# A change to a kernel

A Trainium2 kernel in raw Bass. Each change is traced through the code before it is run; then its result is given, and at the end why.

## The inputs

From the reference program:

~~~python
kernel_name = 'mk_flamingo_gated_d2_seqx_r4_c03db0'
~~~

The reference program's inputs, by name, type and shape:

~~~text
x: float32 [4, 512, 512]
ctx_1024: float32 [4, 512, 256]
g_xattn: float32 [2]
g_ffn: float32 [2]
L0_xattn_in_proj_w: float32 [512, 256]
L0_xattn_conv_w: float32 [512, 4]
L0_xattn_conv_b: float32 [512]
L0_xattn_x_proj_w: float32 [48, 512]
L0_xattn_dt_proj_w: float32 [512, 16]
L0_xattn_dt_proj_b: float32 [512]
L0_xattn_A_log: float32 [512, 16]
L0_xattn_D: float32 [512]
L0_ffn_gate_w: float32 [512, 8]
L0_ffn_w1: float32 [8, 512, 256]
L0_ffn_b1: float32 [8, 256]
L0_ffn_w2: float32 [8, 256, 512]
L0_ffn_b2: float32 [8, 512]
L0_ffn_shared_w1: float32 [512, 512]
L0_ffn_shared_b1: float32 [512]
L0_ffn_shared_w2: float32 [512, 512]
L0_ffn_shared_b2: float32 [512]
L1_xattn_Wq: float32 [128, 256]
L1_xattn_bq: float32 [128]
L1_xattn_Wk: float32 [128, 256]
L1_xattn_bk: float32 [128]
L1_ffn_W1: float32 [2048, 512]
L1_ffn_W2: float32 [512, 2048]
L1_ffn_W3: float32 [2048, 512]
~~~

## The kernel

This version passes the check below. Parts that the changes do not touch are left out, as marked.

~~~python
import itertools
from contextlib import ExitStack
import concourse.bass as bass
from concourse import mybir
F32 = mybir.dt.float32
F16 = mybir.dt.float16
U32 = mybir.dt.uint32
ALU = mybir.AluOpType
ACT = mybir.ActivationFunctionType
AX_X = mybir.AxisListType.X
P = 128
B, L, D = 4, 512, 512
# ... lines 13 to 15 left out
H = 2048
ET, LT, DT, CT = DI // P, L // P, D // P, C // P
HT = (NE * HE + SH) // P
GR = HT // 2
FT = H // P
TT = B * LT
RT = 2 * TT + NE - 1
WS = 64.0
EPS = 1e-5
SLOTS = 8
def scan_block(nc, w, x, ctx_t, x1, xn_rows, b_rows, kept, shared):
# ... lines 27 to 32 left out
    with ExitStack() as stack:
        def sb(name, shape, dt=F32):
            return stack.enter_context(nc.sbuf_tensor("s_" + name, shape, dt))
        def sem(name):
            return stack.enter_context(nc.semaphore("scan_" + name))
# ... lines 38 to 51 left out
        xn = sb("xn", [P, LT, D])
# ... lines 53 to 226 left out
        def _(pool):
            def rstd_of(b):
                pool.wait_ge(stat_done, STATS * (b + 1))
                nc.gpsimd.tensor_scalar(var_eps[:], squares[:], 1.0 / D, EPS, ALU.mult, ALU.add).then_inc(var_done, 1)
# ... lines 231 to 233 left out
                nc.gpsimd.tensor_tensor(shift[:], neg_mean[:], rstd[:], ALU.mult).then_inc(rstd_done, 1)
            def ahead_rstd():
                pool.wait_ge(shared.first_stat, STATS)
                nc.gpsimd.tensor_scalar(ahead[:, 3], ahead[:, 2], 1.0 / D, EPS, ALU.mult, ALU.add).then_inc(shared.first_rstd, 1)
# ... lines 238 to 240 left out
                nc.gpsimd.tensor_tensor(ahead[:, 5], ahead[:, 1], ahead[:, 4], ALU.mult).then_inc(shared.first_rstd, 1)
            def lost_of(b, tiles):
                pool.wait_ge(soft, ET + 2 * b)
                for e in tiles:
                    nc.gpsimd.tensor_tensor(delta[b % 2][:, e, :], sp_y[:, e, :], delta[b % 2][:, e, :], ALU.subtract)\
# ... lines 246 to 256 left out
            def du_of(b, tiles):
                pool.wait_ge(drive_done, unit(b - 1, 0, 0))
                for e in tiles:
                    pool.wait_ge(delta_done, ET * b + e + 1)
                    nc.gpsimd.tensor_tensor(du[b % 2][:, e, :], delta[b % 2][:, e, :], u[:, e, :], ALU.mult).then_inc(du_done, 1)
            def mul_of(b, i):
                pool.wait_ge(sz_done, 2 * (b + 1))
                pool.wait_ge(add_done, added(b, NS - 1, i))
                nc.gpsimd.tensor_tensor(sz[:, i, :], acc[b % 2][:, i, :], sz[:, i, :], ALU.mult).then_inc(mul_done, 1)
            def drive_of(b, n, j):
# ... lines 267 to 271 left out
                nc.gpsimd.tensor_tensor(drive[:, k % RING], du[b % 2][:, 2 * j:2 * j + 2, :],
                                        b_all[:, n, :].unsqueeze(1).broadcast_to([P, 2, L]), ALU.mult).then_inc(drive_done, 1)
# ... lines 274 to 307 left out
        def _(act):
# ... lines 309 to 319 left out
            def proj_of(b):
# ... lines 321 to 324 left out
                nc.scalar.activation(proj[:], work[0][0:64, :], ACT.Copy).then_inc(proj_done, 1)
            def c_of(b):
                act.wait_ge(xproj_done, 2 * b + 2)
                nc.scalar.activation(c_col[:, b % 2], work[1][:, 0:LT * 64].rearrange("p (t c) -> p t c", t=LT), ACT.Copy)\
                    .then_inc(c_done, 1)
            def sum_of(b, tiles):
# ... lines 331 to 334 left out
                for i in tiles:
                    nc.scalar.activation(xn[:, i, :], xs[:, b % 2, i, :], ACT.Copy, accum_out=total[:, i:i + 1]).then_inc(stat_done, 1)
            def mean_of(b):
# ... lines 338 to 340 left out
                nc.scalar.mul(neg_mean[:], total[:], -1.0 / D).then_inc(stat_done, 1)
# ... lines 342 to 347 left out
            def norm_of(b, tiles):
# ... lines 349 to 351 left out
                for i in tiles:
                    nc.scalar.activation(xn[:, i, :], xs[:, b % 2, i, :], ACT.Identity, bias=shift[:, i:i + 1],
                                         scale=rstd[:, i:i + 1]).then_inc(xn_done, 1)
            def ahead_sum(i):
# ... lines 356 to 358 left out
                nc.scalar.activation(shared.xn[:, 0, i, :], kept.x0[:, i, :], ACT.Copy, accum_out=ahead[:, 0, i:i + 1])\
                    .then_inc(shared.first_stat, 1)
            def ahead_mean():
                act.wait_ge(shared.first_stat, LT)
                nc.scalar.mul(ahead[:, 1], ahead[:, 0], -1.0 / D).then_inc(shared.first_stat, 1)
# ... lines 364 to 367 left out
            def ahead_norm(i):
                act.wait_ge(shared.first_rstd, 3)
                nc.scalar.activation(shared.xn[:, 0, i, :], kept.x0[:, i, :], ACT.Identity, bias=ahead[:, 5, i:i + 1],
                                     scale=ahead[:, 4, i:i + 1]).then_inc(shared.first_xn, 1)
# ... lines 372 to 388 left out
            def exp_of(b):
                act.wait_ge(abs_done, ET * (b + 1))
                nc.scalar.activation(sp_y[:], sp_y[:], ACT.Exp, scale=-1.0).then_inc(exp_done, 1)
# ... lines 392 to 404 left out
            def first_exp():
                for e in range(ET):
# ... lines 407 to 410 left out
                    nc.scalar.activation(sp_y[:, e, :], sp_y[:, e, :], ACT.Exp, scale=-1.0).then_inc(exp_done, 1)
            def skip_of(b):
# ... lines 413 to 415 left out
                for e in range(ET):
                    nc.scalar.activation(sp_y[:, e, :], u[:, e, :], ACT.Copy, scale=cols[:, 2, e:e + 1])\
                        .then_inc(skip_done, 1)
            def init_of(b, i):
# ... lines 420 to 423 left out
                nc.scalar.activation(acc[b % 2][:, i, :], turned[g % 2][:], ACT.Copy).then_inc(init_done, 1)
            def scaled_of(b, n):
                if n == 0:
                    act.wait_ge(delta_done, ET * B)
                for i in range(ADDED, LT):
# ... lines 429 to 432 left out
                    nc.scalar.activation(scaled[:, n % 2, i - ADDED, :], turned[g % 2][:], ACT.Copy,
                                         scale=c_col[:, b % 2, i, 48 + n:49 + n]).then_inc(scaled_done, 1)
            def z_of(b, i):
# ... lines 436 to 439 left out
                nc.scalar.activation(sz[:, i, :], turned[g % 2][:], ACT.Copy).then_inc(z_done, 1)
# ... lines 441 to 444 left out
            def decay_of(b, n, j):
# ... lines 446 to 450 left out
                for h in (0, 1):
                    e = 2 * j + h
                    nc.scalar.activation(decay[k % 2][:, h, 1:], delta[b % 2][:, e, 1:], ACT.Exp, scale=a_neg[:, e, n:n + 1])\
                        .then_inc(decay_done, 1)
            for e in range(ET):
                act.wait_ge(inproj_done, e + 1)
                nc.scalar.activation(x_pad[:, e, TAPS - 1:], decay[e // 2][:, e % 2, :], ACT.Copy).then_inc(x_pad_done, 1)
# ... lines 458 to 543 left out
        def _(dve):
            def first_rounded(e):
                dve.wait_ge(exp_done, e + 1)
                nc.vector.tensor_scalar(delta[0][:, e, :], sp_y[:, e, :], 1.0, 1.0, ALU.add, ALU.subtract).then_inc(soft, 1)
# ... lines 548 to 551 left out
            def first_lost(e):
                dve.wait_ge(soft, e + 1)
                nc.vector.tensor_tensor(delta[0][:, e, :], sp_y[:, e, :], delta[0][:, e, :], ALU.subtract).then_inc(lost_done, 1)
# ... lines 555 to 558 left out
            def first_delta(tiles):
# ... lines 560 to 563 left out
                for e in tiles:
                    dve.wait_ge(delta_done, e + 1)
                    nc.vector.tensor_tensor(du[0][:, e, :], delta[0][:, e, :], u[:, e, :], ALU.mult).then_inc(du_done, 1)
            def scan_of(b, n, j):
# ... lines 568 to 576 left out
                nc.vector.tensor_tensor_scan(dst, by, add, 0.0, ALU.mult, ALU.add).then_inc(scan_done, 1)
            def add_of(b, n, tiles):
                if n == 0 and tiles[0] == 0:
                    dve.wait_ge(c_done, b + 1)
                for i in tiles:
# ... lines 582 to 587 left out
                    nc.vector.scalar_tensor_tensor(acc[b % 2][:, i, :], turned[g % 2][:], c_col[:, b % 2, i, 48 + n:49 + n],
                                                   acc[b % 2][:, i, :], ALU.mult, ALU.add).then_inc(add_done, 1)
# ... lines 590 to 594 left out
            def x1_of(b, tiles=range(LT)):
                for i in tiles:
                    dve.wait_ge(mul_done, LT * b + i + 1)
                    nc.vector.scalar_tensor_tensor(xs[:, b % 2, i, :], sz[:, i, :], tanh_g[:, 0:1], xs[:, b % 2, i, :],
                                                   ALU.mult, ALU.add).then_inc(x1_done, 1)
            def last_mul(b, tiles):
                dve.wait_ge(sz_done, 2 * (b + 1))
                for i in tiles:
                    dve.wait_ge(add_done, added(b, NS - 1, i))
                    nc.vector.tensor_tensor(sz[:, i, :], acc[b % 2][:, i, :], sz[:, i, :], ALU.mult).then_inc(mul_done, 1)
            dve.wait_ge(cols_in, 16)
            dve.wait_ge(filled, 4)
            for e in range(ET):
                dve.wait_ge(x_pad_done, e + 1)
                for k in range(TAPS):
                    seen, tap = x_pad[:, e, k:k + L], cols[:, 3 + k, e:e + 1]
                    if k:
                        dve.wait_ge(tap_added, TAPS * e + k)
                        nc.vector.scalar_tensor_tensor(x_conv[:, e, :], seen, tap, x_conv[:, e, :], ALU.mult, ALU.add)\
# ... lines 614 to 617 left out
            for k in range(TAPS):
                for c in range(CT):
                    nc.vector.tensor_tensor(w_tap[:, k, c, :], w_in[:, c, :], tap_rows[:, k, :], ALU.mult).then_inc(taps_done, 1)
# ... lines 621 to 777 left out
class Kept:
    EARLY = 8
    def __init__(self, nc, stack):
        def sb(name, shape, dt=F32):
            return stack.enter_context(nc.sbuf_tensor("kept_" + name, shape, dt))
        self.early_in = stack.enter_context(nc.semaphore("kept_early_in"))
        self.x0 = sb("x0", [P, LT, D])
# ... lines 785 to 792 left out
        self.hada, self.b_qk, self.gates = parts[3:]
    def next_stage(self, w):
        return ((self.ctxs, w["ctx_t"][0].rearrange("(c p) l -> p c l", p=P)), (self.w_q, w["w_q"]), (self.w_k, w["w_k"]),
                (self.b_qk[:, 0:1], w["b_q"]), (self.b_qk[:, 1:2], w["b_k"]), (self.hada, w["hadamard"]),
                (self.gates[:, 0:1], w["g_xattn"][1:2].partition_broadcast(P)),
                (self.gates[:, 1:2], w["g_ffn"][1:2].partition_broadcast(P)))
class Shared:
    CONSTS = 12
    def __init__(self, nc, stack, kept):
        def sb(name, shape, dt=F32):
            return stack.enter_context(nc.sbuf_tensor("shared_" + name, shape, dt))
        def sem(name):
            return stack.enter_context(nc.semaphore("shared_" + name))
        self.rest = sb("rest", [P, B - 1, LT, D])
        self.xn = sb("xn", [P, 2, LT, D])
# ... lines 808 to 811 left out
        sizes = (NE * TT, TT, RT, TT, P, P, DT * NE, HT, 2, D)
# ... lines 813 to 831 left out
def moe_block(nc, w, x1s, xn_rows, expert_out, w_mix, kept, shared):
# ... lines 833 to 841 left out
    MIXC = D // 8
    with ExitStack() as stack:
        def sb(name, shape, dt=F32):
            return stack.enter_context(nc.sbuf_tensor("m_" + name, shape, dt))
        def sem(name):
            return stack.enter_context(nc.semaphore("moe_" + name))
# ... lines 848 to 855 left out
        pick16 = sb("pick16", [GR, GR * P], F16)
        gw = sb("gw", [P, 2, DT * NE], F16)
        bd = sb("bd", [GR, 2, D], F16)
        lower16 = sb("lower16", [P, P], F16)
        ones16 = sb("ones16", [P, P], F16)
        up = sb("up", [P, 2, HT, DT, P], F16)
        dn = sb("dn", [P, 2, HT, D], F16)
        xs = [kept.x0, *(xs_rest[:, b] for b in range(B - 1))]
        lane_hot = xn[:, 0].rearrange("p t d -> p (t d)").bitcast(F16).rearrange("p (k q) -> p k q", q=P)
        reached = xn[:, 1].rearrange("p t d -> p (t d)")[:, 0:2 * TT * RT].rearrange("p (k r) -> p k r", r=RT)
        tile_hot = xn[:, 1].rearrange("p t d -> p (t d)").bitcast(F16)[:, 4 * TT * RT:6 * TT * RT].rearrange("p (k r) -> p k r", r=RT)
# ... lines 867 to 870 left out
        xt = sb("xt", [P, 3, 2, DT, L], F16)
# ... lines 872 to 881 left out
        member16 = sb("member16", [P, NE, TT], F16)
        restart = sb("restart", [P, NE, TT])
        upto = sb("upto", [P, NE, TT])
        upto16 = sb("upto16", [P, NE, TT], F16)
# ... lines 886 to 888 left out
        tiles = sb("tiles", [P, NE])
# ... lines 890 to 901 left out
        h16 = sb("h16", [P, 2, 2, L], F16)
# ... lines 903 to 948 left out
        mix_in = sem("mix_in")
# ... lines 950 to 1016 left out
        def _(pool):
            STAGES = 4
            GROUPS = D // MIXC
            def load_mix(c):
                if c:
                    pool.wait_ge(mixed, 2 * STAGES * c)
                pool.dma_start(mix[:, c % 2], w["w_out"][:, :, c * MIXC:(c + 1) * MIXC]).then_inc(mix_in, 16)
            def mix_stage(c, stage):
                if stage == 0:
                    pool.wait_ge(mix_in, 16 * (c + 1))
# ... lines 1027 to 1033 left out
                for half_of, op in ((0, ALU.add), (1, ALU.subtract)):
                    nc.gpsimd.tensor_tensor(dst[:, :, half_of, :], src[:, :, 0, :], src[:, :, 1, :], op).then_inc(mixed, 1)
            def store_mix(c):
                pool.wait_ge(mixed, 2 * STAGES * (c + 1))
                pool.dma_start(w_mix[:, :, c * MIXC:(c + 1) * MIXC], mix[:, c % 2]).then_inc(mix_out, 16)
# ... lines 1039 to 1076 left out
        def _(act):
            def split_up(k):
                j = ORDER[k]
                act.wait_ge(raw_in[k % 2], 32 * (k // 2 + 1))
                nc.scalar.activation(up[:, 0, 2 * j:2 * j + 2].rearrange("p t c q -> p t (c q)"), raw_up[k % 2], ACT.Copy, scale=WS)\
                    .then_inc(split_hi, 1)
            def split_down(k):
                j = ORDER[k]
                nc.scalar.activation(dn[:, 0, 2 * j:2 * j + 2], raw_dn[:, k % 2], ACT.Copy, scale=WS).then_inc(split_hi, 1)
# ... lines 1086 to 1088 left out
            def turn_hi(b):
                for c in range(DT):
# ... lines 1091 to 1093 left out
                    nc.scalar.activation(xt[:, b % 3, 0, c, :], prep[(USES * b + c) % 2][:], ACT.Copy).then_inc(xT_hi, 1)
            def shared_hi(g):
# ... lines 1096 to 1099 left out
                nc.scalar.activation(hid[:, g % 2, :], bank_up[g % 2][:], ACT.Gelu, bias=b_up[:, h:h + 1], scale=1.0 / WS)\
# ... lines 1101 to 1104 left out
                nc.scalar.activation(h16[:, g % 2, 0, :], hid[:, g % 2, :], ACT.Copy).then_inc(hi_done, 1)
# ... lines 1106 to 1110 left out
            nc.scalar.activation(gw[:, 0, :], small[:], ACT.Copy, scale=WS).then_inc(small_hi, 1)
            nc.scalar.activation(bd[:, 0, :], b_down[:], ACT.Copy, scale=WS).then_inc(small_hi, 1)
            nc.scalar.activation(pick16[:], pick, ACT.Copy).then_inc(small_hi, 1)
            nc.scalar.activation(lower16[:], lower[:], ACT.Copy).then_inc(small_hi, 1)
            split(1)
            for g in range(SHARED):
# ... lines 1117 to 1121 left out
                if g == RANK_AFTER + 1:
                    act.wait_ge(diff_done, 1)
                    nc.scalar.activation(e1[:], diff[:], ACT.Exp, scale=1.0 / WS).then_inc(e1_done, 1)
            def rows_split(t, side):
# ... lines 1126 to 1128 left out
                nc.scalar.activation(xt[:, side, 0, :, 0:P], prep[side][:].rearrange("p (c q) -> p c q", q=P), ACT.Copy)\
                    .then_inc(rows_hi, 1)
            def routed(t, ring, n, e):
# ... lines 1132 to 1137 left out
                for m in (0, 1):
                    ins = nc.scalar.activation(hid[:, side, m * P:(m + 1) * P], bank_up[side][:, m * P:(m + 1) * P], ACT.Gelu,
                                               bias=b_up[:, bass.ds(e[1] * 2 + m, 1)], scale=1.0 / WS)
# ... lines 1141 to 1144 left out
                nc.scalar.activation(h16[:, side, 0, 0:2 * P], hid[:, side, 0:2 * P], ACT.Copy).then_inc(e_hi, 1)
# ... lines 1146 to 1151 left out
        def _(dve):
# ... lines 1153 to 1157 left out
            def split_up(k):
                j = ORDER[k]
                dve.wait_ge(split_hi, 2 * k + 1)
                nc.vector.scalar_tensor_tensor(up[:, 1, 2 * j:2 * j + 2].rearrange("p t c q -> p t (c q)"), raw_up[k % 2], WS,
                                               up[:, 0, 2 * j:2 * j + 2].rearrange("p t c q -> p t (c q)"),
                                               ALU.mult, ALU.subtract).then_inc(split_lo, 1)
            def split_down(k):
                j = ORDER[k]
                dve.wait_ge(split_hi, 2 * k + 2)
                nc.vector.scalar_tensor_tensor(dn[:, 1, 2 * j:2 * j + 2], raw_dn[:, k % 2], WS, dn[:, 0, 2 * j:2 * j + 2],
                                               ALU.mult, ALU.subtract).then_inc(split_lo, 1)
# ... lines 1169 to 1180 left out
            def norm_of(b):
# ... lines 1182 to 1187 left out
                for i in range(LT):
                    t = LT * b + i
                    nc.vector.tensor_scalar(xn[:, b % 2, i, :], xs[b][:, i, :], mv[:, t, 0:1], rstd[:, t:t + 1],
                                            ALU.subtract, ALU.mult).then_inc(xn_done, 1)
            def turn_lo(b):
                for c in range(DT):
                    dve.wait_ge(xT_hi, DT * b + c + 1)
                    nc.vector.tensor_tensor(xt[:, b % 3, 1, c, :], prep[(USES * b + c) % 2][:], xt[:, b % 3, 0, c, :], ALU.subtract)\
# ... lines 1196 to 1208 left out
            def members():
                nc.vector.tensor_tensor(diff[:], top[:, :, 1], top[:, :, 0], ALU.subtract).then_inc(diff_done, 1)
# ... lines 1211 to 1217 left out
                link(nc.vector.tensor_tensor_scan(upto[:].rearrange("p e t -> p (e t)"), restart[:].rearrange("p e t -> p (e t)"),
                                                  member[:].rearrange("p e t -> p (e t)"), 0.0, ALU.mult, ALU.add))
                nc.vector.tensor_copy(upto16[:], upto[:]).then_inc(member_done, 1)
            def places():
# ... lines 1222 to 1227 left out
                link(nc.vector.tensor_tensor_scan(ends[:], restart[:, 0:NE, 1], tiles[:], 0.0, ALU.mult, ALU.add))
                link(nc.vector.tensor_tensor(base[:], ends[:], tiles[:], ALU.subtract))
                link(nc.vector.scalar_tensor_tensor(rank[:], over(base[:], 2, [P, NE, TT]), float(P), rank[:], ALU.mult, ALU.add))
                for k in (0, 1):
                    ins = nc.vector.tensor_tensor(place[:, k], chosen[:, k], rank[:], ALU.mult)
# ... lines 1233 to 1240 left out
            def reach():
# ... lines 1242 to 1248 left out
                link(nc.vector.scalar_tensor_tensor(low[:], high[:], float(-P), slots, ALU.mult, ALU.add))
                link(nc.vector.tensor_scalar_add(low[:], low[:], float(P)))
            def tile_of():
                link(nc.vector.tensor_tensor(reached[:, :, 0:RT - 1], reached[:, :, 0:RT - 1], reached[:, :, 1:RT], ALU.subtract))
                for k in (0, 1):
                    rows = slice(TT * k, TT * (k + 1))
                    nc.vector.tensor_tensor(tile_hot[:, rows], reached[:, rows], over(token_no[:], 2, [P, TT, RT]), ALU.mult)\
# ... lines 1256 to 1265 left out
            def token_gates():
# ... lines 1267 to 1269 left out
                link(nc.vector.tensor_tensor(ge[:, 2, :], e1[:], ge[:, 1, :], ALU.mult))
                nc.vector.tensor_scalar_mul(scaled[:], ge[:, 1:3, :], scale_out[:])
            def shared_lo(g):
                dve.wait_ge(hi_done, g + 1)
                nc.vector.tensor_tensor(h16[:, g % 2, 1, :], hid[:, g % 2, :], h16[:, g % 2, 0, :], ALU.subtract).then_inc(h_done, 1)
            def x1s_of(b):
                dve.wait_ge(down_done, ST * (b + 1))
                for i in range(LT):
                    nc.vector.scalar_tensor_tensor(xs[b][:, i, :], bank_out[i][:], scale_out[:], xs[b][:, i, :],
                                                   ALU.mult, ALU.add).then_inc(x1s_done, 1)
# ... lines 1280 to 1284 left out
            link(nc.vector.tensor_scalar_mul(scale_out[:], tanh_g[:, 0:1], 1.0 / WS))
            dve.wait_ge(small_hi, 2)
            nc.vector.scalar_tensor_tensor(gw[:, 1, :], small[:], WS, gw[:, 0, :], ALU.mult, ALU.subtract).then_inc(small_lo, 1)
            nc.vector.scalar_tensor_tensor(bd[:, 1, :], b_down[:], WS, bd[:, 0, :], ALU.mult, ALU.subtract).then_inc(small_lo, 1)
# ... lines 1289 to 1326 left out
            def rows_split(t, side):
                dve.wait_ge(rows_hi, t + 1)
                nc.vector.tensor_tensor(xt[:, side, 1, :, 0:P], prep[side][:].rearrange("p (c q) -> p c q", q=P),
                                        xt[:, side, 0, :, 0:P], ALU.subtract).then_inc(prep_read, 1)
            def y_of(t, side, n, e):
# ... lines 1332 to 1334 left out
                nc.vector.scalar_tensor_tensor(y[:, side, :], bias, WS, bank_out[side][:], ALU.mult, ALU.add).then_inc(out_free, 1)
            def routed(t, ring, n, e):
# ... lines 1337 to 1342 left out
                nc.vector.tensor_tensor(h16[:, side, 1, 0:2 * P], hid[:, side, 0:2 * P], h16[:, side, 0, 0:2 * P], ALU.subtract)\
# ... lines 1344 to 1350 left out
        def _(pe):
# ... lines 1352 to 1362 left out
            def logits(b):
# ... lines 1364 to 1366 left out
                for i in range(LT):
                    n = 0
                    for c in range(DT):
                        for xh, wh in ((0, 0), (0, 1), (1, 0)):
                            mm = nc.tensor.matmul(dst[:, i * NE:(i + 1) * NE], xt[:, b % 3, xh, c, i * P:(i + 1) * P],
# ... lines 1372 to 1389 left out
            def shared_up(g):
# ... lines 1391 to 1397 left out
                for c in range(DT):
                    for wh, xh in ((0, 0), (0, 1), (1, 0)):
                        mm = nc.tensor.matmul(bank_up[g % 2][:], up[:, wh, NE * 2 + g % ST, c, :], xt[:, b % 3, xh, c, :],
# ... lines 1401 to 1403 left out
            def shared_down(g):
                b = g // ST
                if g % ST == 0:
# ... lines 1407 to 1410 left out
                    for i in range(LT):
                        for hl in (0, 1):
                            nc.tensor.matmul(bank_out[i][:], pick16[:, NE * P:(NE + 1) * P], bd[:, hl, :], start=(hl == 0), stop=False)
# ... lines 1414 to 1444 left out
            def up_products(side, e):
                for m in (0, 1):
                    n = 0
                    for c in range(DT):
                        for wh, xh in ((0, 0), (0, 1), (1, 0)):
                            wt = up[:, wh, bass.ds(e * 2 + m, 1), c, :].rearrange("p o q -> p (o q)")
                            yield bank_up[side][:, m * P:(m + 1) * P], wt, xt[:, side, xh, c, 0:P], n == 0, n == 3 * DT - 1
# ... lines 1452 to 1477 left out
                if downs:
                    product(*downs[-1]).then_inc(e_down, 1)
            def last_down(t, side, e):
                pe.wait_ge(e_lo, t + 1)
                pe.wait_ge(out_free, t + 1)
                for args in down_products(side, e):
                    mm = product(*args)
                mm.then_inc(e_down, 1)
            pe.wait_ge(tables_done, 1)
            pe.wait_ge(split_lo, 2 * len(ORDER))
            pe.wait_ge(gelu_done, SHARED)
            rows_turn(0, 0, 0)
            last = tiles_of(pe, routed, mybir.EngineType.PE)
            for t in (RT - 2, RT - 1):
                last_down(t, t % 2, last[t - RT + 2])
def ffn_block(nc, w, ctx_t, x1s, expert_out, w_mix, out, kept):
    FIRST_AT = dict(experts=2, norm2=3, qk=3, energy=4, exp=6, xq=6, probT=8, product=10, norm3=11, xT=13)
# ... lines 1495 to 1501 stand in the diff
            return stack.enter_context(nc.sbuf_tensor("f_" + name, shape, dt))
        def sem(name):
            return stack.enter_context(nc.semaphore("ffn_" + name))
        ident, hada, gates, w_q, w_k, b_qk, ctxs = kept.ident, kept.hada, kept.gates, kept.w_q, kept.w_k, kept.b_qk, kept.ctxs
        where, gate = kept.where, kept.gate
        tanh_g = sb("tanh_g", [P, 2])
        scale_x = sb("scale_x", [P, 1])
# ... lines 1509 to 1515 stand in the diff
        qk = sb("qk", [P, 2, L])
        xs = [kept.x0, sb("xs", [P, LT, D])]
        xn = sb("xn", [P, LT, D])
        stat = sb("stat", [P, LT, 6])
        mv = sb("mv", [P, LT, 2])
        var_eps = sb("var_eps", [P, LT])
        rstd = sb("rstd", [P, LT])
        neg_max = sb("neg_max", [P, LT])
        total = sb("total", [P, LT])
        inv = sb("inv", [P, LT])
        energy = sb("energy", [P, LT, L])
        prob = sb("prob", [P, LT, L])
        probT = sb("probT", [P, 2, LT, L], F16)
# ... lines 1529 to 1534 stand in the diff
        bank_g = stack.enter_context(nc.psum_tensor("ffn_g", [P, 512], F32))
        bank_u = stack.enter_context(nc.psum_tensor("ffn_u", [P, 512], F32))
        prep = [stack.enter_context(nc.psum_tensor(f"ffn_prep{i}", [P, 512], F32)) for i in range(2)]
        bank_out = [stack.enter_context(nc.psum_tensor(f"ffn_out{i}", [P, 512], F32)) for i in range(LT)]
        x_in = [sem("x_in_even"), sem("x_in_odd")]
        ctx_in = sem("ctx_in")
        inv_done = sem("inv_done")
# ... lines 1542 to 1548 stand in the diff
        split_hi = sem("split_hi")
        split_lo = sem("split_lo")
        half_set = sem("half_set")
        tanh_done = sem("tanh_done")
        var_done = sem("var_done")
        rstd_done = sem("rstd_done")
        xn_done = sem("xn_done")
        filled = [sem("filled0"), sem("filled1")]
        qk_done = sem("qk_done")
        max_done = sem("max_done")
        energy_done = sem("energy_done")
        exp_done = sem("exp_done")
        prob_done = sem("prob_done")
        xq_hi = sem("xq_hi")
        xq_done = sem("xq_done")
        probT_hi = sem("probT_hi")
        probT_done = sem("probT_done")
        x3_done = sem("x3_done")
# ... lines 1567 to 1614 left out
            return n + 1 if n < 1 else n + LT
        def mix_bank(t):
            return prep[t % 2]
        def two(t, first):
            return (2 * (t - first), 2 * (t - first) + 1) if first <= t <= first + 1 else ()
        @block.sync
        def _(sp):
            def load(b):
                sp.wait_ge(filled[1], USES * (b - 1) + K // 2 + 1)
                sp.dma_start(ctxs, ctx_t[b].rearrange("(c p) l -> p c l", p=P)).then_inc(ctx_in, 16)
                if b >= 2:
                    sp.wait_ge(out_sent[b % 2], 16 * (b // 2))
                sp.dma_start(xs[b % 2][:], x1s[b].rearrange("(t p) d -> p t d", p=P)).then_inc(x_in[b % 2], 16)
            def raw_of(t):
                if t >= 2:
                    sp.wait_ge(split_hi, 2 * (t - 1))
                    sp.wait_ge(split_lo, 2 * (t - 1))
                sp.dma_start(raw[:, t % 2, 0], w["w_gate"][:, t, :]).then_inc(raw_in[t % 2], 16)
# ... lines 1633 to 1657 stand in the diff
                if b + 1 < B:
                    sp.wait_ge(out_done, LT * (b + 1))
                    sp.dma_start(out[b].rearrange("(t p) d -> p t d", p=P), xs[b % 2][:]).then_inc(out_sent[b % 2], 16)
            for i in range(LT):
                sp.wait_ge(out_done, LT * (B - 1) + i + 1)
                sp.dma_start(out[B - 1, i * P:(i + 1) * P], xs[(B - 1) % 2][:, i, :]).then_inc(out_sent[(B - 1) % 2], 16)
            sp.wait_ge(out_sent[0], 16 * (B // 2))
            sp.wait_ge(out_sent[1], 16 * (B // 2 - 1 + LT))
        @block.gpsimd
        def _(pool):
            nc.gpsimd.memset(half[:], -0.5).then_inc(half_set, 1)
            pool.wait_ge(half_set, 1)
            for n in range(2 * B):
                if n % 2 == 0:
                    b = n // 2
                    if b:
                        full(pool, XT + 3, b - 1)
                        pool.wait_ge(x3_done, LT * b)
                    for i in range(LT):
                        t = LT * b + i
                        for k, dst in enumerate((xn, second)):
                            pool.indirect_dma_start(dst[:, i, :], None, expert_out.rearrange("t p d -> (t p) d"),
                                                    bass.IndirectOffsetOnAxis(where[:, k, t:t + 1], 0)).then_inc(y_in[i], 16)
                if n == 1:
                    for i in range(LT):
                        pool.wait_ge(var_done, i + 2)
                        nc.gpsimd.tensor_tensor(rstd[:, i:i + 1], var_eps[:, i:i + 1], half[:, i:i + 1], ALU.pow).then_inc(rstd_done, 1)
                else:
                    pool.wait_ge(var_done, norms(n))
                    nc.gpsimd.tensor_tensor(rstd[:], var_eps[:], half[:], ALU.pow).then_inc(rstd_done, 1)
        @block.scalar
        def _(act):
            def split(t):
# ... lines 1691 to 1696 stand in the diff
                    nc.scalar.activation(wo[:, 0, t, :], mix_bank(t)[:], ACT.Copy, scale=MIX).then_inc(mix_hi, 1)
            def qk_of(b):
                if b:
                    full(act, ENERGY + 3, b - 1)
                full(act, Q, b)
                nc.scalar.activation(qk[:, 0, :], bank(Q, b)[:], ACT.Identity, bias=b_qk[:, 0:1]).then_inc(qk_done, 1)
                full(act, K, b)
                nc.scalar.activation(qk[:, 1, :], bank(K, b)[:], ACT.Identity, bias=b_qk[:, 1:2]).then_inc(qk_done, 1)
            def copy_energy(b, tiles):
                for i in tiles:
                    full(act, ENERGY + i, b)
                    if b >= 2 and i == 0:
                        act.wait_ge(exp_done, LT * b)
                    nc.scalar.activation(energy[:, i, :], bank(ENERGY + i, b)[:], ACT.Copy).then_inc(energy_done, 1)
            def exp_of(b):
                for i in range(LT):
                    act.wait_ge(max_done, LT * b + i + 1)
                    if b and i == 0:
# ... lines 1715 to 1717 left out
            def normalise_first():
                for i in range(LT):
                    act.wait_ge(inv_done, i + 1)
                    nc.scalar.activation(prob[:, i, :], prob[:, i, :], ACT.Copy, scale=inv[:, i:i + 1]).then_inc(prob_done, 1)
            def copy_xq(b, tiles):
                for c in tiles:
# ... lines 1724 to 1726 left out
                    nc.scalar.activation(xq[:, 0, c, :], bank(XQ + c, b)[:], ACT.Copy).then_inc(xq_hi, 1)
            def copy_probT(b, tiles):
                for c in tiles:
                    full(act, PROBT + c, b)
                    if b and c == 0:
                        act.wait_ge(x3_done, LT * b)
                    nc.scalar.activation(probT[:, 0, c, :], bank(PROBT + c, b)[:], ACT.Copy, scale=PROBS).then_inc(probT_hi, 1)
            def turn_hi(b, tiles):
                for c in tiles:
                    full(act, XT + c, b)
                    if b >= 2 and c == 0:
                        act.wait_ge(down_done, FT * (b - 1))
                    nc.scalar.activation(xt[:, b % 2, 0, c, :], bank(XT + c, b)[:], ACT.Copy).then_inc(xT_hi, 1)
            def tile(t, side, b, first):
                act.wait_ge(g_done, t + (FT * b + 1))
                if not first:
                    act.wait_ge(hid_done, t + (FT * b - 1))
# ... lines 1744 to 1755 stand in the diff
                at = LATER_AT if b else FIRST_AT
# ... lines 1757 to 1762 stand in the diff
                        mix(MIX_DOWN.get(t, ()))
                    if b + 1 < B:
                        if t == at["qk"]:
                            qk_of(b + 1)
                        copy_energy(b + 1, two(t, at["energy"]))
                        if t == at["exp"]:
                            exp_of(b + 1)
                        copy_xq(b + 1, two(t, at["xq"]))
                        copy_probT(b + 1, two(t, at["probT"]))
                        turn_hi(b + 1, two(t, at["xT"]))
        @block.vector
        def _(dve):
            links = [0]
            def link(ins):
                links[0] += 1
                ins.then_inc(chain, 1)
                dve.wait_ge(chain, links[0])
            def split(t):
                dve.wait_ge(split_hi, 2 * t + 2)
# ... lines 1782 to 1787 stand in the diff
                    nc.vector.scalar_tensor_tensor(wo[:, 1, t, :], mix_bank(t)[:], MIX, wo[:, 0, t, :], ALU.mult, ALU.subtract)\
                        .then_inc(mix_lo, 1)
            def add_expert(b, i):
                t = LT * b + i
                dve.wait_ge(y_in[i], 32 * (b + 1))
                link(nc.vector.scalar_tensor_tensor(xs[b % 2][:, i, :], xn[:, i, :], gate[:, 0, t:t + 1], xs[b % 2][:, i, :],
                                                    ALU.mult, ALU.add))
                nc.vector.scalar_tensor_tensor(xs[b % 2][:, i, :], second[:, i, :], gate[:, 1, t:t + 1], xs[b % 2][:, i, :],
                                               ALU.mult, ALU.add).then_inc(x2_done, 1)
            def add_experts(b):
                dve.wait_ge(x_in[b % 2], 16 * ((b + 1) // 2))
                for i in range(LT):
                    add_expert(b, i)
            def stats_of(b, ready, target, i):
                dve.wait_ge(ready, target)
                return nc.vector.bn_stats(stat[:, i, :], xs[b % 2][:, i, :])
            def variance(ins):
                link(ins)
# ... lines 1806 to 1809 left out
            def norm_of(n, b):
# ... lines 1811 to 1814 left out
                for i in range(LT):
                    nc.vector.tensor_scalar(xn[:, i, :], xs[b % 2][:, i, :], mv[:, i, 0:1], rstd[:, i:i + 1],
                                            ALU.subtract, ALU.mult).then_inc(xn_done, 1)
            def norm_tile(i):
                dve.wait_ge(rstd_done, i + 2)
                nc.vector.tensor_scalar(xn[:, i, :], xs[0][:, i, :], mv[:, i, 0:1], rstd[:, i:i + 1],
                                        ALU.subtract, ALU.mult).then_inc(xn_done, 1)
# ... lines 1822 to 1843 left out
            def xq_lo(b, tiles):
                for c in tiles:
                    dve.wait_ge(xq_hi, DT * b + c + 1)
                    nc.vector.tensor_tensor(xq[:, 1, c, :], bank(XQ + c, b)[:], xq[:, 0, c, :], ALU.subtract).then_inc(xq_done, 1)
            def probT_lo(b, tiles):
                for c in tiles:
                    dve.wait_ge(probT_hi, LT * b + c + 1)
                    nc.vector.scalar_tensor_tensor(probT[:, 1, c, :], bank(PROBT + c, b)[:], PROBS, probT[:, 0, c, :],
                                                   ALU.mult, ALU.subtract).then_inc(probT_done, 1)
            def x3_of(b, tiles):
                for i in tiles:
                    full(dve, PRODUCT + i, b)
                    nc.vector.scalar_tensor_tensor(xs[b % 2][:, i, :], bank(PRODUCT + i, b)[:], scale_x[:], xs[b % 2][:, i, :],
                                                   ALU.mult, ALU.add).then_inc(x3_done, 1)
            def turn_lo(b, tiles):
                for c in tiles:
                    dve.wait_ge(xT_hi, DT * b + c + 1)
                    nc.vector.tensor_tensor(xt[:, b % 2, 1, c, :], bank(XT + c, b)[:], xt[:, b % 2, 0, c, :], ALU.subtract)\
                        .then_inc(xT_lo, 1)
            def tile(t, side, b, first):
                dve.wait_ge(silu_done, t + (FT * b + 1))
                dve.wait_ge(u_done, t + (FT * b + 1))
                nc.vector.scalar_tensor_tensor(hid[:, side, :], bank_u[:], 1.0 / WS, sg[:, side, :], ALU.mult, ALU.mult).then_inc(hid_done, 1)
# ... lines 1867 to 1871 left out
                nc.vector.tensor_tensor(h16[:, side, 1, :], hid[:, side, :], h16[:, side, 0, :], ALU.subtract).then_inc(h_done, 1)
            def out_of(b):
                dve.wait_ge(down_done, FT * (b + 1))
                for i in range(LT):
                    nc.vector.scalar_tensor_tensor(xs[b % 2][:, i, :], bank_out[i][:], scale_out[:], xs[b % 2][:, i, :],
                                                   ALU.mult, ALU.add).then_inc(out_done, 1)
            dve.wait_ge(tanh_done, 1)
            nc.vector.tensor_scalar_mul(scale_out[:], tanh_g[:, 1:2], 1.0 / WS)
            nc.vector.tensor_scalar_mul(scale_x[:], tanh_g[:, 0:1], 1.0 / PROBS)
            for i in range(LT):
                add_expert(0, i)
                ins = stats_of(0, x2_done, i + 1, i)
                if i < LT - 1:
                    max_of(0, (i,))
            variance(ins)
            max_of(0, (LT - 1,))
            norm_of(0, 0)
            inverse_first()
            split(0)
            xq_lo(0, range(DT))
            probT_lo(0, range(LT))
            full(dve, XQ + 3, 0)
            for i in range(LT):
                x3_of(0, (i,))
                link(stats_of(0, x3_done, i + 1, i))
                link(nc.vector.bn_aggr(mv[:, i, :], stat[:, i, :]))
                nc.vector.tensor_scalar_add(var_eps[:, i:i + 1], mv[:, i, 1:2], EPS).then_inc(var_done, 1)
                if i:
# ... lines 1900 to 1911 stand in the diff
                        mix(MIX_DOWN.get(t, ()))
                    if b + 1 < B:
                        if t == at["experts"]:
                            add_experts(b + 1)
                        if t == at["norm2"]:
                            stats_and_norm(2 * b + 2, b + 1, x2_done, LT * (b + 2))
                        max_of(b + 1, two(t, at["energy"]))
                        if t == at["exp"]:
                            normalise(b + 1)
                        xq_lo(b + 1, two(t, at["xq"]))
                        probT_lo(b + 1, two(t, at["probT"]))
                        x3_of(b + 1, two(t, at["product"]))
                        if t == at["norm3"]:
                            stats_and_norm(2 * b + 3, b + 1, x3_done, LT * (b + 2))
                        turn_lo(b + 1, two(t, at["xT"]))
                out_of(b)
        @block.tensor
        def _(pe):
            def fill(mm, use):
                mm.then_inc(filled[use % 2], 1)
            def queries(b):
# ... lines 1933 to 1961 left out
            def turn_prob(b, tiles):
                for c in tiles:
                    pe.wait_ge(prob_done, LT * (b + 1))
                    empty(pe, PROBT + c, b)
                    for i in range(LT):
                        mm = nc.tensor.transpose(bank(PROBT + c, b)[:, i * P:(i + 1) * P], prob[:, i, c * P:(c + 1) * P], ident)
                    fill(mm, PROBT + c)
            def product(b, tiles):
                for i in tiles:
                    pe.wait_ge(xq_done, DT * (b + 1))
                    pe.wait_ge(probT_done, LT * (b + 1))
                    empty(pe, PRODUCT + i, b)
                    n = 0
                    for c in range(DT):
                        for xh, ph in ((0, 0), (0, 1), (1, 0)):
                            mm = nc.tensor.matmul(bank(PRODUCT + i, b)[:], xq[:, xh, c, i * P:(i + 1) * P], probT[:, ph, c, :],
                                                  start=(n == 0), stop=(n == 3 * DT - 1))
                            n += 1
# ... lines 1980 to 1991 stand in the diff
                if b == 0:
                    pe.wait_ge(split_lo, 2 * (t + 1))
                if not first:
                    pe.wait_ge(hid_done, t + FT * b)
                for weight, dst, done in ((wg, bank_g, g_done), (wl, bank_u, u_done)):
                    n = 0
                    for c in range(DT):
                        if first:
                            pe.wait_ge(xT_lo, c + 1)
                        for wh, xh in ((0, 0), (0, 1), (1, 0)):
                            mm = nc.tensor.matmul(dst[:], at(weight[:, wh, :, c, :], t), xt[:, b % 2, xh, c, :],
                                                  start=(n == 0), stop=(n == 3 * DT - 1))
                            n += 1
                    mm.then_inc(done, 1)
            def tile_down(t, side, b, first=False, last=False):
                pe.wait_ge(h_done, t + (FT * b + 1))
                for i in range(LT):
# ... lines 2009 to 2020 left out
            for b in range(B):
# ... lines 2022 to 2024 left out
                for t in range(FT + 1):
                    if t < FT:
                        tile_up(t, b, first=b == 0 and t == 0)
                    if b == 0:
                        mix(MIX_UP.get(t, ()))
# ... lines 2030 to 2035 left out
                    if b == 0:
                        mix(MIX_DOWN.get(t, ()))
# ... lines 2038 to 2045 left out
def layout(a):
    import numpy as np
    def tiles(m, p=P):
# ... lines 2049 to 2064 left out
    return {
# ... lines 2066 to 2077 left out
        "w_down": np.ascontiguousarray(down.reshape(HT, P, D).transpose(1, 0, 2)),
        "b_up": col(np.concatenate([a["L0_ffn_b1"].reshape(-1), a["L0_ffn_shared_b1"]])),
        "b_down": np.concatenate([a["L0_ffn_b2"], a["L0_ffn_shared_b2"][None], zeros(1, D)]),
# ... lines 2081 to 2094 left out
def program(nc, w, out):
    x1 = nc.dram_tensor("x1_scratch", [B, L, D], F32, kind="Internal").ap()
    x1s = nc.dram_tensor("x1s_scratch", [B, L, D], F32, kind="Internal").ap()
    xn_rows = nc.dram_tensor("xn_scratch", [B * L, D], F32, kind="Internal").ap()
    expert_out = nc.dram_tensor("expert_out_scratch", [RT, P, D], F32, kind="Internal").ap()
    b_rows = nc.dram_tensor("b_rows_scratch", [B, NS, L], F32, kind="Internal").ap()
    w_mix = nc.dram_tensor("w_mix_scratch", [P, FT, D], F32, kind="Internal").ap()
    with ExitStack() as stack:
        kept = Kept(nc, stack)
        with ExitStack() as first:
            shared = Shared(nc, first, kept)
            scan_block(nc, w, w["x"], w["ctx_t"], x1, xn_rows, b_rows, kept, shared)
            moe_block(nc, w, x1s, xn_rows, expert_out, w_mix, kept, shared)
        ffn_block(nc, w, w["ctx_t"], x1s, expert_out, w_mix, out, kept)
def kernel(**inputs):
# ... lines 2110 to 2115 left out
    out = nc.dram_tensor("out", [B, L, D], F32, kind="ExternalOutput").ap()
# ... lines 2117 to 2119 left out
~~~

## The check

Each version is built for the chip and then run in the instruction-level simulator with its race detector on. The run must end, and the outputs must be finite and agree with the reference within bounds. A version can fail by a data race, a semaphore race, a deadlock, NaN or inf, wrong values, a read of memory that it has not written, or a refusal by the build. The simulator fills memory that was never written with NaN and refuses most reads of bytes that still belong to an earlier tile. The race detector takes semaphore waits and drains, with what follows from them, as order. Queue order serves between TensorE's matmuls and transposes, except in the row-tile case below; on another engine it does not order a compute instruction's write after an earlier compute instruction's read, whatever the distance. It also counts as data races, when nothing orders them, two engines on one PSUM bank and 32-partition quadrant, reads included; two matmuls from different row tiles of one tiling mode into one bank and quadrant; and two Pool instructions in which different Q7 cores both read or both write the same 16 partitions, the cores being counted from each operand's start partition. A wait on an engine's compute instruction covers its earlier compute instructions. Most reads of SBUF or PSUM bytes last written under another tensor's name are refused, padding included.

## Change 1, to the kernel above

~~~diff
--- before.py
+++ after.py
@@ -1495,7 +1495,7 @@
     LATER_AT = dict(experts=0, norm2=1, qk=1, energy=2, exp=4, xq=5, probT=7, product=9, norm3=10, xT=12)
     MIX_UP, MIX_DOWN = {0: (2, 3), 1: (4, 5), 2: (8, 9), 3: (12, 13)}, {1: (6, 7), 2: (10, 11), 3: (14, 15)}
     PROBS = 4096.0
-    MIX = WS * float(H) ** -0.5
+    MIX = float(H) ** -0.5
     USES = 11
     with ExitStack() as stack:
         def sb(name, shape, dt=F32):
@@ -1509,7 +1509,8 @@
         scale_out = sb("scale_out", [P, 1])
         half = sb("half", [P, LT])
         raw = sb("raw", [P, 2, 2, DT * P])
-        raw_mix = sb("raw_mix", [P, 4, D])
+        raw_mix = sb("raw_mix", [P, 2, D])
+        mix16 = sb("mix16", [P, 2, 2, D], F16)
         wg = sb("wg", [P, 2, FT, DT, P], F16)
         wl = sb("wl", [P, 2, FT, DT, P], F16)
         wo = sb("wo", [P, 2, FT, D], F16)
@@ -1529,6 +1530,7 @@
         second = sb("second", [P, LT, D])
         xq = second[:].rearrange("p i d -> p (i d)").bitcast(F16).rearrange("p (h c l) -> p h c l", h=2, c=DT)
         xt = sb("xt", [P, 2, 2, DT, L], F16)
+        hada16 = xt[:, 1, 0, 0, 0:P]
         sg = sb("sg", [P, 2, L])
         hid = sb("hid", [P, 2, L])
         h16 = sb("h16", [P, 2, 2, L], F16)
@@ -1542,7 +1544,10 @@
         y_in = [sem(f"y_in{i}") for i in range(LT)]
         x2_done = sem("x2_done")
         raw_in = [sem("raw_in_even"), sem("raw_in_odd")]
-        mix_in = [sem(f"mix_in{i}") for i in range(4)]
+        mix_in = [sem(f"mix_in{i}") for i in range(2)]
+        raw_hi = sem("raw_hi")
+        raw_lo = sem("raw_lo")
+        hada_done = sem("hada_done")
         mix_done = sem("mix_done")
         mix_hi = sem("mix_hi")
         mix_lo = sem("mix_lo")
@@ -1633,25 +1638,28 @@
                 sp.dma_start(raw[:, t % 2, 1], w["w_lin"][:, t, :]).then_inc(raw_in[t % 2], 16)
             def mix_of(tiles):
                 for t in tiles:
-                    if t >= LT:
-                        sp.wait_ge(mix_done, t - LT + 1)
-                    sp.dma_start(raw_mix[:, t % 4], w_mix[:, t, :]).then_inc(mix_in[t % 4], 16)
+                    if t >= 2:
+                        sp.wait_ge(raw_lo, t - 1)
+                    sp.dma_start(raw_mix[:, t % 2], w_mix[:, t, :]).then_inc(mix_in[t % 2], 16)
             for i in range(LT):
                 sp.wait_ge(y_in[i], 32)
             raw_of(0)
-            mix_of(range(LT))
+            mix_of((0, 1))
             raw_of(1)
+            mix_of((2, 3))
             raw_of(2)
-            mix_of((4, 5, 6, 7))
             load(1)
+            mix_of((4, 5))
             raw_of(3)
+            mix_of((6, 7))
+            raw_of(4)
             mix_of((8, 9))
-            raw_of(4)
-            mix_of((10, 11, 12, 13))
             raw_of(5)
-            mix_of((14, 15))
+            mix_of((10, 11))
             for t in range(6, FT):
                 raw_of(t)
+                if t in (6, 7):
+                    mix_of((2 * t, 2 * t + 1))
             for b in range(B):
                 if 2 <= b + 1 < B:
                     load(b + 1)
@@ -1691,6 +1699,12 @@
                 act.wait_ge(raw_in[t % 2], 32 * (t // 2 + 1))
                 nc.scalar.activation(wg[:, 0, t].rearrange("p c q -> p (c q)"), raw[:, t % 2, 0], ACT.Copy, scale=WS).then_inc(split_hi, 1)
                 nc.scalar.activation(wl[:, 0, t].rearrange("p c q -> p (c q)"), raw[:, t % 2, 1], ACT.Copy, scale=WS).then_inc(split_hi, 1)
+            def halve(tiles):
+                for t in tiles:
+                    act.wait_ge(mix_in[t % 2], 16 * (t // 2 + 1))
+                    if t >= 2:
+                        act.wait_ge(mix_done, t - 1)
+                    nc.scalar.activation(mix16[:, t % 2, 0], raw_mix[:, t % 2], ACT.Copy, scale=WS).then_inc(raw_hi, 1)
             def mix(tiles):
                 for t in tiles:
                     act.wait_ge(mix_done, t + 1)
@@ -1744,12 +1758,14 @@
                 nc.scalar.activation(sg[:, side, :], bank_g[:], ACT.Silu, scale=1.0 / WS).then_inc(silu_done, 1)
             act.wait_ge(kept.early_in, 16 * kept.EARLY)
             nc.scalar.activation(tanh_g[:], gates, ACT.Tanh).then_inc(tanh_done, 1)
+            nc.scalar.activation(hada16, hada, ACT.Copy).then_inc(hada_done, 1)
             qk_of(0)
             exp_of(0)
             split(0)
             normalise_first()
             copy_xq(0, range(DT))
             copy_probT(0, range(LT))
+            halve((0, 1))
             mix((0, 1))
             turn_hi(0, range(DT))
             for b in range(B):
@@ -1757,6 +1773,9 @@
                 for t in range(FT):
                     if b == 0 and t + 1 < FT:
                         split(t + 1)
+                    if b == 0:
+                        halve(MIX_UP.get(t, ()))
+                        halve(MIX_DOWN.get(t, ()))
                     tile(t, t % 2, b, b == 0 and t < 2)
                     if b == 0:
                         mix(MIX_UP.get(t, ()))
@@ -1782,6 +1801,11 @@
                 for n, dst in enumerate((wg, wl)):
                     nc.vector.scalar_tensor_tensor(dst[:, 1, t].rearrange("p c q -> p (c q)"), raw[:, t % 2, n], WS,
                                                    dst[:, 0, t].rearrange("p c q -> p (c q)"), ALU.mult, ALU.subtract).then_inc(split_lo, 1)
+            def halve(tiles):
+                for t in tiles:
+                    dve.wait_ge(raw_hi, t + 1)
+                    nc.vector.scalar_tensor_tensor(mix16[:, t % 2, 1], raw_mix[:, t % 2], WS, mix16[:, t % 2, 0],
+                                                   ALU.mult, ALU.subtract).then_inc(raw_lo, 1)
             def mix(tiles):
                 for t in tiles:
                     dve.wait_ge(mix_hi, t + 1)
@@ -1900,12 +1924,16 @@
                     norm_tile(i - 1)
             norm_tile(LT - 1)
             turn_lo(0, range(DT))
+            halve((0, 1))
             mix((0, 1))
             for b in range(B):
                 at = LATER_AT if b else FIRST_AT
                 for t in range(FT):
                     if b == 0 and t + 1 < FT:
                         split(t + 1)
+                    if b == 0:
+                        halve(MIX_UP.get(t, ()))
+                        halve(MIX_DOWN.get(t, ()))
                     tile(t, t % 2, b, b == 0 and t < 2)
                     if b == 0:
                         mix(MIX_UP.get(t, ()))
@@ -1980,12 +2008,16 @@
                     fill(mm, PRODUCT + i)
             def mix(tiles):
                 for t in tiles:
-                    pe.wait_ge(mix_in[t % 4], 16 * (t // 4 + 1))
+                    if t == 0:
+                        pe.wait_ge(hada_done, 1)
+                    pe.wait_ge(raw_lo, t + 1)
                     if t < 2:
                         pe.wait_ge(x3_done, t + 1)
                     else:
                         pe.wait_ge(mix_lo, t - 1)
-                    nc.tensor.matmul(mix_bank(t)[:], hada, raw_mix[:, t % 4], start=True, stop=True).then_inc(mix_done, 1)
+                    for hl in (0, 1):
+                        mm = nc.tensor.matmul(mix_bank(t)[:], hada16, mix16[:, t % 2, hl], start=(hl == 0), stop=(hl == 1))
+                    mm.then_inc(mix_done, 1)
             def at(m, t):
                 return m[:, t] if isinstance(t, int) else m[:, bass.ds(t, 1)].rearrange("p o n -> p (o n)")
             def tile_up(t, b, first=False):
~~~

### Trace

1. The hunks, in order.
 - `MIX` drops the factor `WS`.
 - `raw_mix` shrinks from 4 slots to 2; `mix16` [P, 2, 2, D] F16 is new.
 - `hada16` is new: a view of `xt[:, 1, 0, 0, 0:P]`.
 - `mix_in` goes from 4 semaphores to 2; `raw_hi`, `raw_lo`, `hada_done` are new.
 - SP: `mix_of` waits on `raw_lo` instead of `mix_done`, uses slot `t % 2`, and is interleaved differently with `raw_of` and `load(1)`.
 - ACT: new `halve`; a cast of `hada` into `hada16`; `halve((0, 1))` before `mix((0, 1))`; halves in the loop before `tile`.
 - DVE: new `halve`; `halve((0, 1))` after `turn_lo(0, range(DT))` and before `mix((0, 1))`; halves in the loop.
 - PE: `mix` waits on `hada_done` and `raw_lo`, and issues two F16 matmuls into `prep[t % 2]`.

2. Space and scale. `raw_mix` was 4*512*4 = 8192 bytes per partition and is now 4096; `mix16` is 2*2*512*2 = 4096. The net change is zero, and `hada16` takes no new bytes. Semaphores change by -2 +3 = +1, against the 256 on the core, of which some are reserved; the total cannot be formed. Scale: the old bank held H·raw, copied with WS*H^-0.5. The new bank holds H·(WS*raw), copied with H^-0.5. The product is the same.

3. Operand legality. Stationary `hada16` is [128, 128] F16, moving `mix16[:, t % 2, hl]` is [128, 512] F16, and the output is one [128, 512] F32 bank of 2 KiB. The Trainium skill's PSUM page allows 512 fp32 columns in one bank, with the first matmul clearing the written bits and the later one adding. `start=(hl == 0)` gives exactly that pair. If the `hadamard` entries are ±1, the F16 cast is exact; their values are not printed.

4. Who writes `hada16` before its read, and is it overwritten too early? ACT waits on `kept.early_in` at 16*8; `next_stage` lists 8 transfers, `hada` among them. The cast increments `hada_done`, and PE waits for 1 at t == 0. Batch 0 uses `xt[:, 0]`. The first other writer of side 1 is `turn_hi(1, (0, 1))` at loop trip 13, since `FIRST_AT["xT"]` is 13. The last mix tiles, 14 and 15, belong to trip 3, and ACT's own `act.wait_ge(mix_done, t + 1)` for t = 15 precedes trip 13. The write is ordered after the last read.

5. Slot reuse of `raw_mix`. For t = 2, SP waits for `raw_lo` >= 1, so DVE has finished reading tile 0. DVE read it after `raw_hi` >= 1, so ACT's read is complete too. For t = 15, the wait is `raw_lo` >= 14, covering tile 13 in the same slot. `mix_in[t % 2]`: tile 2 is issued only after ACT passed its wait for 16 on the even semaphore, so 32 cannot be mixed up with 16. No race.

6. Slot reuse of `mix16`. ACT, t = 2: `mix_done` >= 1 means both matmuls of tile 0 are complete, because the increment sits on the second matmul and TensorE completes matmuls in program order. DVE writes half 1 after `raw_hi` >= 3, which carries the same order. PE reads after `raw_lo` >= t + 1, which carries ACT's half through the DVE wait on `raw_hi`. No race here either.

7. Do the queues make progress at tiles 0 and 1? The three engines reach the following, in program order.
 - ACT: `copy_probT(0, range(LT))`, `halve((0, 1))`, `mix((0, 1))`, `turn_hi(0, range(DT))`.
 - DVE: `norm_tile(LT - 1)`, `turn_lo(0, range(DT))`, `halve((0, 1))`, `mix((0, 1))`.
 - PE `mix`, t = 0: waits for `hada_done` >= 1, `raw_lo` >= 1 and `x3_done` >= 1.

8. ACT in detail. `halve((0, 1))` needs `mix_in[0]` >= 16 and `mix_in[1]` >= 16; SP issues both transfers right after `raw_of(0)`, so `raw_hi` reaches 2. Then `mix` at t = 0 executes `act.wait_ge(mix_done, t + 1)`, that is `mix_done` >= 1. `turn_hi(0, ...)` stands behind this wait, so `xT_hi` is still 0.

9. PE in detail. `mix_done` is incremented only by `mm.then_inc(mix_done, 1)` in PE's `mix`, behind `pe.wait_ge(raw_lo, t + 1)` = 1. `raw_lo` is incremented only in DVE's `halve`.

10. DVE in detail. Before it can reach `halve((0, 1))` it runs `turn_lo(0, range(DT))`, whose first trip, b = 0 and c = 0, is `dve.wait_ge(xT_hi, DT * b + c + 1)`, so `xT_hi` >= 1. The printed increment of `xT_hi` is in ACT's `turn_hi`, which step 8 places behind the wait for `mix_done`.

11. The cycle is closed: ACT waits for `mix_done` 1, PE waits for `raw_lo` 1, DVE waits for `xT_hi` 1, and that increment is behind ACT's wait. Could another path lift one of the three? No second writer of `raw_lo` or `mix_done` appears. Before the change PE needed only `mix_in[0]` and `x3_done` for tile 0. DVE gave `x3_done` in the x3 loop before `turn_lo`, so ACT's mix-then-turn order and DVE's turn-then-mix order were compatible. The new dependence of PE on DVE's `halve` makes them incompatible.

12. SP order. `mix_of((2, 3))` waits for `raw_lo` 1 and then 2, so SP also stops there, with `raw_of(2)` and `load(1)` behind it. This is a consequence of the cycle. With `raw_lo` at 2 it would move on.

13. Loop placements. At trip 0 ACT would run `split(1)` and then `halve((2, 3))`, whose waits are `mix_done` >= 1 and 2, both given by the prologue tiles. DVE runs `split(1)` and then the same halves. SP has tiles 2 and 3 queued before `raw_of(2)`. At trip 1, ACT halves 4, 5, 6 and 7 before `tile(1)`. Tile 6 needs `mix_done` >= 5, so PE must mix tile 4. PE's call `mix(MIX_UP.get(1))` stands after `tile_up(1)`, and its `mix_lo` waits for tiles 4 and 5 ask for 3 and 4, from trip 0. Tile 6's half is therefore not obviously blocked, but tile 7 needs `mix_done` >= 6, also met by tile 5. The partly hidden loop order need not be settled, because step 11 comes first.

14. Forecast. Memory order and arithmetic of the new path hold. The cycle of step 11 lies in the prologue, rests on printed waits only, and does not depend on timing. ACT, PE and DVE stop for ever before the first mixed tile, so the version is expected to hang.

Verdict before the run: it deadlocks (chance of passing: 2 in 100).

### Result

The version deadlocked.

~~~text
DeadlockException: Deadlock detected!
simulate(): machine quiescent with 25 timeline(s) still parked — deadlock:
  core 0 I-10236: parked on SemWait { wait: SyncWait { sync_type: semaphore, id: 214, ant_name: Some("ffn_raw_lo"), wait_mode: sem_ge_imm, wait_value: Some(1), wait_reg: None }, receive_overhead_ns: 12 }
  core 0 I-8221: parked on SemWait { wait: SyncWait { sync_type: semaphore, id: 214, ant_name: Some("ffn_raw_lo"), wait_mode: sem_ge_imm, wait_value: Some(1), wait_reg: None }, receive_overhead_ns: 0 }
  core 0 I-8370: parked on SemWait { wait: SyncWait { sync_type: semaphore, id: 227, ant_name: Some("ffn_filled1"), wait_mode: sem_ge_imm, wait_value: Some(11), wait_reg: None }, receive_overhead_ns: 8 }
  core 0 I-8508: parked on SemWait { wait: SyncWait { sync_type: semaphore, id: 216, ant_name: Some("ffn_mix_done"), wait_mode: sem_ge_imm, wait_value: Some(1), wait_reg: None }, receive_overhead_ns: 8 }
[cut]
~~~

## Trying a fix

Step 11 found the cycle: the message's ffn_mix_done 1 is ACT's wait; its ffn_raw_lo 1 fits PE and SP. DVE's xT_hi is in the cut part. Another cycle waits at trip 3: ACT halves tile 14, queued behind raw_of(7), which needs split_hi 12 from trip 4.

~~~diff
--- before.py
+++ after.py
@@ -1659,6 +1659,6 @@
             for t in range(6, FT):
                 raw_of(t)
-                if t in (6, 7):
-                    mix_of((2 * t, 2 * t + 1))
+                if t == 6:
+                    mix_of((12, 13, 14, 15))
             for b in range(B):
                 if 2 <= b + 1 < B:
@@ -1924,6 +1924,6 @@
                     norm_tile(i - 1)
             norm_tile(LT - 1)
+            halve((0, 1))
             turn_lo(0, range(DT))
-            halve((0, 1))
             mix((0, 1))
             for b in range(B):
~~~

DVE now needs only raw_hi before raising raw_lo, and ACT gives raw_hi ahead of its mix_done wait. The parked filled1 wait for 11 fits Pool past rstd, hence all products done. Tiles 14 and 15 now wait only for raw_lo 13 and 14 after raw_of(6), all met in trip 3. Space, counts and buffer guards stay unchanged. The hidden PE order and the unprinted Hadamard values remain the risk. Chance of passing: 88 in 100.

The patched version passed the check.

The run confirms that the patched version ends and its values agree; it was not run on a chip. The patch cures both cycles without dropping a part of the change, though neither hunk was tested alone. `raw_of(7)` now stands behind the loads of tiles 14 and 15, but its own wait for `split_hi` 12 comes later anyway. Linking the `filled1` wait to Pool, and so to finished products, rested partly on left-out lines. DVE's wait for `xT_hi` does not appear in the printed part of the message; it follows from the code.

## Why change 1 failed

The deciding rule comes from the code: each queue runs in order, and a wait blocks what follows. In the passing kernel PE's `mix` waited on `mix_in` and `x3_done`, so DVE's turn-then-mix order was harmless.

The second fault obeys the same rule on SP's queue: a load must not stand behind a wait whose increment comes after the load's own consumer. In trip 3 ACT has given `split_hi` 10 when it reaches `halve((14, 15))`.

A chip would hang too; the Trainium skill's page on debugging hangs names unsatisfiable semaphore waits as a cause.

The trace in hindsight. Step 11 decided it, joining the waits of steps 8 to 10. Step 13 stopped early, with "need not be settled": it followed the halves to tile 7 and missed tile 14, whose load stood behind SP's `raw_of(7)`. The first result does not reach that place. It settles step 11's question whether another increment could break the ring. Step 3 left the `hadamard` values open; the patched version keeps the F16 cast and passes, so its outputs agree within bounds in the simulator.

To carry over. When a change puts a new producer stage between existing ones on several in-order queues, write each queue's prologue order side by side and follow every new wait back to its increment. Do the same for loads queued behind other waiting loads, up to the last tile.
